# Re-timing the QKV, V and output-projection matmuls, the next batch's input split and the Q/K restacking in the hand-built timetable

A Trainium2 kernel in raw Bass, reviewed for correctness before it was run.

## The reference

~~~python
import numpy as np
import jax
import jax.numpy as jnp
def _softmax(x, axis=-1):
    return jax.nn.softmax(x, axis=axis)
def _gelu(x):
    return jax.nn.gelu(x, approximate=True)
def _silu(x):
    return jax.nn.silu(x)
def _sigmoid(x):
    return jax.nn.sigmoid(x)
def _layernorm(x, axis=-1, eps=1e-05):
    m = jnp.mean(x, axis=axis, keepdims=True)
    v = jnp.var(x, axis=axis, keepdims=True)
    return (x - m) / jnp.sqrt(v + eps)
def _scatter_add(tgt, idx, src, axis=0):
    return tgt.at[idx].add(src)
def _segment_sum(src, seg, n):
    return jax.ops.segment_sum(src, seg, n)
kernel_name = 'mk_decoder_postln_d1_seqx_r4_4ed880'
def setup_inputs(seed: int=0):
    np.random.seed(seed)
    _w = jnp.asarray
    def _rec_inputs():
        import jax
        import jax.numpy as jnp
        _rk = jax.random.key(seed)
        x = 0.0001212 + 1 * jax.random.normal(jax.random.fold_in(_rk, 1), (4, 512, 512), jnp.float32)
        _lenS = 512 - jax.random.randint(jax.random.fold_in(_rk, 7), (4,), 0, max(1, 512 // 4) + 1, jnp.int32)
        _lenS2 = 512 - jax.random.randint(jax.random.fold_in(_rk, 8), (4,), 0, max(1, 512 // 4) + 1, jnp.int32)
        _ctx_2048P = jax.random.normal(jax.random.fold_in(_rk, 11), (4, 16, 512), jnp.float32)
        _ctx_2048c = jax.random.dirichlet(jax.random.fold_in(_rk, 511), 0.3 * jnp.ones((16,), jnp.float32), (4, 512))
        _ctx_2048t = jnp.einsum('bsk,bkd->bsd', _ctx_2048c, _ctx_2048P)
        _ctx_2048t = _ctx_2048t * jax.lax.rsqrt(jnp.mean(jnp.square(_ctx_2048t)) + 1e-12) * 0.953939
        ctx_2048 = 0.000173663 + 1.0001 * (_ctx_2048t + 0.3 * jax.random.normal(jax.random.fold_in(_rk, 611), (4, 512, 512), jnp.float32))
        return (x, ctx_2048)
    x, ctx_2048 = _rec_inputs()
    def _L0_attn_setup():
        import jax, jax.numpy as jnp
        import numpy as np
        import math
        HIDDEN = 512
        NUM_HEADS = 16
        HEAD_SIZE = HIDDEN // NUM_HEADS
        BATCH = 2
        SEQ = 512
        key = jax.random.key(seed)
        k_x, k_wq, k_bq, k_wo, k_bo = jax.random.split(key, 5)
        scale_in = 1.0 / math.sqrt(HIDDEN)
        return {'x': jax.random.normal(k_x, (BATCH, SEQ, HIDDEN), dtype=jnp.float32), 'Wqkv': jax.random.normal(k_wq, (HIDDEN, 3 * HIDDEN), dtype=jnp.float32) * scale_in, 'bqkv': jax.random.normal(k_bq, (3 * HIDDEN,), dtype=jnp.float32) * 0.01, 'Wo': jax.random.normal(k_wo, (HIDDEN, HIDDEN), dtype=jnp.float32) * scale_in, 'bo': jax.random.normal(k_bo, (HIDDEN,), dtype=jnp.float32) * 0.01}
    _L0_attn_all = _L0_attn_setup()
    _L0_attn_in = {k: v for k, v in _L0_attn_all.items() if k in ('Wqkv', 'bqkv', 'Wo', 'bo')}
    del _L0_attn_all
    def _L0_xattn_setup():
        import jax, jax.numpy as jnp
        import numpy as np
        B_DIM, T_DIM, C_DIM = (16, 256, 512)
        def _wkv(w, u, k, v):
            Bn, Tn, Cn = k.shape
            NEG_INF = jnp.float32(-1e+38)
            def step(carry, kv_t):
                p, q, o = carry
                kt, vt = kv_t
                no = jnp.maximum(o, u + kt)
                A = jnp.exp(o - no)
                E = jnp.exp(u + kt - no)
                y = (A * p + E * vt) / (A * q + E)
                no2 = jnp.maximum(w + o, kt)
                A2 = jnp.exp(w + o - no2)
                E2 = jnp.exp(kt - no2)
                return ((A2 * p + E2 * vt, A2 * q + E2, no2), y)
            init = (jnp.zeros((Bn, Cn), k.dtype), jnp.zeros((Bn, Cn), k.dtype), jnp.full((Bn, Cn), NEG_INF, k.dtype))
            kT = jnp.moveaxis(k, 1, 0)
            vT = jnp.moveaxis(v, 1, 0)
            _, yT = jax.lax.scan(step, init, (kT, vT))
            return jnp.moveaxis(yT, 0, 1)
        key = jax.random.key(seed)
        k1, k2, k3, k4 = jax.random.split(key, 4)
        w = -jnp.exp(jax.random.normal(k1, (C_DIM,), jnp.float32))
        u = jax.random.normal(k2, (C_DIM,), jnp.float32)
        k = jax.random.normal(k3, (B_DIM, T_DIM, C_DIM), jnp.float32)
        v = jax.random.normal(k4, (B_DIM, T_DIM, C_DIM), jnp.float32)
        return {'B': B_DIM, 'T': T_DIM, 'C': C_DIM, 'w': w, 'u': u, 'k': k, 'v': v}
    _L0_xattn_all = _L0_xattn_setup()
    _L0_xattn_in = {k: v for k, v in _L0_xattn_all.items() if k in ('w', 'u')}
    del _L0_xattn_all
    def _L0_ffn_setup():
        import jax, jax.numpy as jnp
        import numpy as np
        ZERO_POINT = 128.0
        def _dequant(wq, scale):
            return (wq.astype(jnp.float32) - ZERO_POINT) * scale[:, None]
        key = jax.random.key(seed)
        ks = jax.random.split(key, 7)
        H, I = (512, 2048)
        B, S = (2, 512)
        hidden_state = jax.random.normal(ks[0], (B, S, H), dtype=jnp.float32)
        gate_w = jax.random.randint(ks[1], (I, H), 0, 64, dtype=jnp.int32)
        up_w = jax.random.randint(ks[2], (I, H), 0, 64, dtype=jnp.int32)
        down_w = jax.random.randint(ks[3], (H, I), 0, 64, dtype=jnp.int32)
        gate_scale = jax.random.uniform(ks[4], (I,), dtype=jnp.float32) * 0.02
        up_scale = jax.random.uniform(ks[5], (I,), dtype=jnp.float32) * 0.02
        down_scale = jax.random.uniform(ks[6], (H,), dtype=jnp.float32) * 0.02
        return {'hidden_state': hidden_state, 'gate_w': gate_w, 'gate_scale': gate_scale, 'up_w': up_w, 'up_scale': up_scale, 'down_w': down_w, 'down_scale': down_scale}
    _L0_ffn_all = _L0_ffn_setup()
    _L0_ffn_in = {k: v for k, v in _L0_ffn_all.items() if k in ('gate_w', 'gate_scale', 'up_w', 'up_scale', 'down_w', 'down_scale')}
    del _L0_ffn_all
    return {'x': x, 'ctx_2048': ctx_2048, 'L0_attn_Wqkv': _L0_attn_in['Wqkv'], 'L0_attn_bqkv': _L0_attn_in['bqkv'], 'L0_attn_Wo': _L0_attn_in['Wo'], 'L0_attn_bo': _L0_attn_in['bo'], 'L0_xattn_w': _L0_xattn_in['w'], 'L0_xattn_u': _L0_xattn_in['u'], 'L0_ffn_gate_w': _L0_ffn_in['gate_w'], 'L0_ffn_gate_scale': _L0_ffn_in['gate_scale'], 'L0_ffn_up_w': _L0_ffn_in['up_w'], 'L0_ffn_up_scale': _L0_ffn_in['up_scale'], 'L0_ffn_down_w': _L0_ffn_in['down_w'], 'L0_ffn_down_scale': _L0_ffn_in['down_scale']}
def reference(x, ctx_2048, L0_attn_Wqkv, L0_attn_bqkv, L0_attn_Wo, L0_attn_bo, L0_xattn_w, L0_xattn_u, L0_ffn_gate_w, L0_ffn_gate_scale, L0_ffn_up_w, L0_ffn_up_scale, L0_ffn_down_w, L0_ffn_down_scale):
    import jax
    import jax.numpy as jnp
    def _L0_attn_ref(x, Wqkv, bqkv, Wo, bo):
        import jax, jax.numpy as jnp
        import numpy as np
        import math
        HIDDEN = 512
        NUM_HEADS = 16
        HEAD_SIZE = HIDDEN // NUM_HEADS
        BATCH = 2
        SEQ = 512
        b, s, _ = x.shape
        kqv = x @ Wqkv + bqkv
        kqv = kqv.reshape(b, s, 3, NUM_HEADS, HEAD_SIZE)
        q = kqv[:, :, 0]
        k = kqv[:, :, 1]
        v = kqv[:, :, 2]
        scores = jnp.einsum('bsnh,btnh->bnst', k, q) / math.sqrt(HEAD_SIZE)
        ones = jnp.ones_like(scores)
        scores = jnp.triu(scores) + -10000.0 * jnp.tril(ones, k=-1)
        attn = jax.nn.softmax(scores, axis=2)
        out = jnp.einsum('bnkq,bknh->bqnh', attn, v)
        out = out.reshape(b, s, NUM_HEADS * HEAD_SIZE)
        return out @ Wo + bo
    def _L0_xattn_ref(B, T, C, w, u, k, v):
        import jax, jax.numpy as jnp
        import numpy as np
        B_DIM, T_DIM, C_DIM = (16, 256, 512)
        def _wkv(w, u, k, v):
            Bn, Tn, Cn = k.shape
            NEG_INF = jnp.float32(-1e+38)
            def step(carry, kv_t):
                p, q, o = carry
                kt, vt = kv_t
                no = jnp.maximum(o, u + kt)
                A = jnp.exp(o - no)
                E = jnp.exp(u + kt - no)
                y = (A * p + E * vt) / (A * q + E)
                no2 = jnp.maximum(w + o, kt)
                A2 = jnp.exp(w + o - no2)
                E2 = jnp.exp(kt - no2)
                return ((A2 * p + E2 * vt, A2 * q + E2, no2), y)
            init = (jnp.zeros((Bn, Cn), k.dtype), jnp.zeros((Bn, Cn), k.dtype), jnp.full((Bn, Cn), NEG_INF, k.dtype))
            kT = jnp.moveaxis(k, 1, 0)
            vT = jnp.moveaxis(v, 1, 0)
            _, yT = jax.lax.scan(step, init, (kT, vT))
            return jnp.moveaxis(yT, 0, 1)
        return _wkv(w, u, k, v)
    def _L0_ffn_ref(hidden_state, gate_w, gate_scale, up_w, up_scale, down_w, down_scale):
        import jax, jax.numpy as jnp
        import numpy as np
        ZERO_POINT = 128.0
        def _dequant(wq, scale):
            return (wq.astype(jnp.float32) - ZERO_POINT) * scale[:, None]
        Wg = _dequant(gate_w, gate_scale)
        Wu = _dequant(up_w, up_scale)
        Wd = _dequant(down_w, down_scale)
        g = jnp.einsum('bsh,ih->bsi', hidden_state, Wg)
        u = jnp.einsum('bsh,ih->bsi', hidden_state, Wu)
        h = jax.nn.silu(g) * u
        return jnp.einsum('bsi,hi->bsh', h, Wd)
    x = _layernorm(x + _L0_attn_ref(x, L0_attn_Wqkv, L0_attn_bqkv, L0_attn_Wo, L0_attn_bo), axis=-1)
    x = _layernorm(x + _L0_xattn_ref(4, 512, 512, L0_xattn_w, L0_xattn_u, x, ctx_2048), axis=-1)
    x = _layernorm(x + _L0_ffn_ref(x, L0_ffn_gate_w, L0_ffn_gate_scale, L0_ffn_up_w, L0_ffn_up_scale, L0_ffn_down_w, L0_ffn_down_scale), axis=-1)
    return x
_drawn_inputs = setup_inputs
def setup_inputs(seed=0):
    import zlib
    import numpy as np
    out = dict(_drawn_inputs(seed))
    spreads = {}
    factors = {'L0_attn_bqkv': 3.601, 'L0_attn_bo': 2.924}
    for name, (base, spread) in spreads.items():
        noise = np.random.default_rng([zlib.crc32(name.encode()), seed]).standard_normal(out[name].shape)
        drawn = base * np.exp(spread * noise) if base else spread * noise
        out[name] = jnp.asarray(drawn.astype(out[name].dtype))
    for name, factor in factors.items():
        out[name] = (out[name] * factor).astype(out[name].dtype)
    return out
~~~

## The kernel before

This version passed the check below.

Parts that the change does not touch are left out, as marked.

~~~python
from contextlib import ExitStack
import concourse.bass as bass
from concourse import mybir
ALU = mybir.AluOpType
ACT = mybir.ActivationFunctionType
F32 = mybir.dt.float32
F16 = mybir.dt.float16
BF16 = mybir.dt.bfloat16
B, S, D, NH, HD, I = 4, 512, 512, 16, 32, 2048
P = 128
T = S // P
NG = B * T
NHG = 4 * NG
IT = I // P
WS = 64.0
SC = 1.0 / (float(HD) ** 0.5 * WS * WS)
EPS = 1e-5
EOFF = {0: 0, 1: 128, 2: 384, 3: 768}
ALL = (0, 1, 2, 3, 4, 5, 6, 7)
TRI = ((2,), (1, 3), (0,))
TOFF = {0: 0, 1: 512, 3: 896, 2: 1024}
TBASE = {0: 1024, 1: 512, 2: 0}
CHUNKS = ((0, 128), (512, 640), (1024, 1536), (128, 512), (640, 1024))
PARTS = ((0, 0, 128), (1, 512, 128), (2, 1024, 512), (3, 128, 128), (3, 256, 128), (3, 384, 128), (4, 640, 128),
         (4, 768, 128), (4, 896, 128))
PART_OF = {("q", 0): 0, ("k", 0): 1, ("v", 0): 2, ("q", 1): 3, ("q", 2): 4, ("q", 3): 5, ("k", 1): 6, ("k", 2): 7,
           ("k", 3): 8}
SBANK, TBANK, GBANK = (0, 1, 2), (3, 4), (5, 6, 7)
CONSTS = ("ident", "mask", "cnt", "clip", "lt", "bv")
CONSTS2 = ("bo", "wc", "uc", "gs", "us")
PVS = 2
WKV_AT = {(0, 0): (6, 6), (0, 1): (6, 15), (0, 2): (7, 4), (0, 3): (7, 10), (1, 0): (10, 6), (1, 1): (11, 4),
          (1, 2): (12, 4), (1, 3): (13, 4)}
WKV_IN = {(2, 0): (0, 7), (2, 1): (0, 11), (2, 2): (0, 15), (2, 3): (0, 17), (3, 0): (1, 2), (3, 1): (1, 7),
          (3, 2): (1, 12), (3, 3): (1, 16)}
YT_IN = {1: ((0, 6), (0, 7), (0, 8), (0, 9)), 2: ((1, 4), (1, 5), (1, 6), (1, 7)), 3: ((2, 2), (2, 3), (2, 4), (2, 5))}
X2_IN = {1: ((0, 12), (0, 13), (0, 14), (0, 15)), 2: ((1, 12), (1, 13), (1, 14), (1, 15)), 3: ((2, 12), (2, 13), (2, 14), (2, 15))}
WO_IN, ZERO_IN = (10, 11, 12, 13), 7
COPIES_ON_DVE = ()
VCUT, WCUT, WCUT2 = 12, 3, 12
QOFF, V0, V1, U0, U1, U2, W0, W1, W2, W3 = 11, 2, 11, 3, 4, 13, 3, 12, 0, 6
EARLY, E0, YTS, ZPS, WOS, X2S = 4, 8, 2, 2, 4, 1
XLOAD, XSPLIT = (14, 15, 18, 19), (1, 2, 5, 6)
NSLOT, SP2, HOLD = (3, 1, 1, 1), 3, 11
class Timetable:
    def __init__(self):
        self.order, self.slot, self.held_back, self.place = [], 0, [], {}
        self.bank, self.before, self.unfinished = {}, {}, set()
        self.owner = {k: None for k in range(8)}
        self.turns = {k: 0 for k in range(8)}
        self.n_units, self.pool = 0, GBANK
    def add(self, *piece):
        self.place[piece] = len(self.order)
        self.order.append(piece)
    def late(self, slots, task):
        self.held_back.append((self.slot + slots, task))
        self.held_back.sort(key=lambda x: x[0])
    def tick(self):
        self.slot += 1
        while self.held_back and self.held_back[0][0] <= self.slot:
            self.held_back.pop(0)[1]()
    def flush(self, until=None):
        while self.held_back and until not in self.place:
            self.held_back.pop(0)[1]()
    def unit(self, *piece, pool=None):
        pool = pool or self.pool
        def emptied(k):
            last = self.owner[k]
            never = (2 if last in self.unfinished else 1) << 30
            return (self.place.get(EMPTIED[last[0]](*last[1:]), never) if last else -1, self.turns[k])
        k = min(pool, key=emptied)
        if self.owner[k]:
            self.flush(EMPTIED[self.owner[k][0]](*self.owner[k][1:]))
        self.n_units += 1
        self.turns[k] = self.n_units
        self.bank[piece], self.before[piece], self.owner[k] = k, self.owner[k], piece
        return k
def early(b, it):
    return b == 0 and it < EARLY
def on_dve(H, item):
    return item == 0 and H // 4 in COPIES_ON_DVE
EMPTIED = {
    "qk": lambda n, kind: ("low", n, kind),
    "v": lambda b, t: ("vtake", b, t),
    "later": lambda b: ("suf", b),
    "pv": lambda n: ("t2", n),
    "sv": lambda n: ("t1", n),
    "spread": lambda n, which: ("t3", n) if which else ("eb", n),
    "wo": lambda b, t: ("r1", b, t),
    "x1t": lambda b, c: ("ek", b, c),
    "yt": lambda b, t: ("r2", b, t),
    "x2t": lambda b, c: ("x2l", b, c),
    "gate": lambda b, it: ("aa" if early(b, it) else "th", b, it),
    "up": lambda b, it: ("hf", b, it),
    "y": lambda b, t: ("yd", b, t),
    "score": lambda H, i: ("weigh", H, i),
    "turn": lambda H, item: ("et2" if on_dve(H, item) else "et", H, item),
}
def timetable():
    tt = Timetable()
    add, late, tick = tt.add, tt.late, tt.tick
    def qk_units(n):
        def part(kind, p):
            if p == 0:
                tt.unit("qk", n, kind)
                tt.unfinished.add(("qk", n, kind))
            add("qk", n, kind, p)
            if p == 2:
                tt.unfinished.discard(("qk", n, kind))
                late(1, lambda: add("high", n, kind))
                late(2, lambda: low(kind))
        def low(kind):
            add("low", n, kind)
            add("put", n, kind)
            if kind == "k":
                late(0, lambda: add("stack", n))
        return [lambda kind=kind, p=p: part(kind, p) for kind in "qk" for p in range(3)]
    def v_units(b):
        def part(t, p):
            if p == 0:
                tt.unit("v", b, t)
                tt.unfinished.add(("v", b, t))
            add("v", b, t, p)
            if p == 2:
                tt.unfinished.discard(("v", b, t))
                late(1, lambda: add("vtake", b, t))
                if t == T - 1:
                    late(4, later)
        def later():
            tt.unit("later", b)
            add("later", b)
            late(1, lambda: add("suf", b))
        return [lambda t=t, p=p: part(t, p) for t in range(T) for p in range(3)]
    def wo_units(b):
        def part(t, p):
            if p == 0:
                tt.flush(("ol", 4 * b + 3))
                tt.unit("wo", b, t)
                tt.unfinished.add(("wo", b, t))
            add("wo", b, t, p)
            if p == 2:
                tt.unfinished.discard(("wo", b, t))
                late(1, lambda: residual(t))
        def residual(t):
            add("r1", b, t)
            if t == T - 1:
                add("rstd", 0, b, 0, T)
                late(1, lambda: add("norm", 0, b, 0, T))
        return [lambda t=t, p=p: part(t, p) for t in range(T) for p in range(3)]
    n_score, n_turn = [0], [0]
    def score(H, i):
        tt.unit("score", H, i, pool=SBANK[n_score[0] % 3:][:1])
        n_score[0] += 1
        add("score", H, i)
    def weigh(H, i):
        add("weigh", H, i)
        late(2, lambda: add("exp", H, i))
    def turn(H, item):
        tt.unit("turn", H, item, pool=TBANK[n_turn[0] % 2:][:1])
        n_turn[0] += 1
        add("turn", H, item)
        late(0, lambda: add("et2" if on_dve(H, item) else "et", H, item))
    def spread(n, which):
        tt.unit("spread", n, which)
        add("spread", n, which)
        if which == 0:
            late(1, lambda: add("eb", n))
    def normed(n, hold):
        def first():
            add("t1", n)
            add("t2", n)
        tt.unfinished.discard(("pv", n))
        late(2, first)
        return lambda: (late(1, lambda: add("t3", n)), late(1 + hold, lambda: add("oh", n)),
                        late(4 + hold, lambda: add("ol", n)))
    def wkv(b, c):
        def ek():
            if b or c:
                tt.flush(("divide", *divmod(T * b + c - 1, T), T - 1))
            add("ek", b, c)
        tt.flush(("norm", 0, b, 0, T))
        tt.unit("x1t", b, c)
        add("x1t", b, c)
        late(1, ek)
        late(2, lambda: add("scan_q", b, c))
        late(3, lambda: add("scan_p", b, c))
        for k in range(T):
            late(4 + k, lambda k=k: add("divide", b, c, k))
    def yt(b, t):
        def residual():
            add("r2", b, t)
            if t == T - 1:
                add("rstd", 1, b, 0, T)
                late(1, lambda: add("norm", 1, b, 0, T))
                if b < 2:
                    add("load_ct", 2 * b + 1)
        tt.flush(("divide", b, T - 1, T - 1))
        tt.unit("yt", b, t)
        add("yt", b, t)
        late(3, residual)
    def x2t(b, c):
        tt.flush(("norm", 1, b, 0, T))
        tt.unit("x2t", b, c)
        add("x2t", b, c)
        add("x2h", b, c)
        add("x2l", b, c)
    def gu_parts(b, it, pools):
        def part(p):
            name = "gate" if p < 2 else "up"
            if p % 2 == 0:
                tt.unit(name, b, it, pool=pools[p // 2])
                tt.unfinished.add((name, b, it))
            add(name, b, it, p % 2)
            if p % 2:
                tt.unfinished.discard((name, b, it))
            if p == 1:
                add("th", b, it)
                if early(b, it):
                    add("aa", b, it)
            if p == 3:
                add("hf", b, it)
                add("hh", b, it)
                add("hl", b, it)
        return [lambda p=p: part(p) for p in range(4)]
    def gu(b, it):
        for u in gu_parts(b, it, (ALL, ALL)):
            u()
    def y(b, t):
        tt.unit("y", b, t)
        add("y", b, t)
        add("yd", b, t)
        add("r3", b, t)
        add("rstd", 2, b, t, t + 1)
        late(1, lambda: last(b, t))
    def last(b, t):
        add("norm", 2, b, t, t + 1)
        add("out", b, t)
    add("loads")
    add("split_x", 0, 0)
    add("split_w", 0)
    for k in (1, 2, 3):
        add("split_x", 0, k)
    add("split_w", 1)
    add("scale_bqk")
    add("split_w", 2)
    for u in qk_units(0):
        u()
    tick()
    tick()
    for p in (3, 6, 4, 7, 5, 8):
        add("split_w", p)
    for u in v_units(0):
        u()
        tick()
    for i in (3, 2, 1, 0):
        score(0, i)
        weigh(0, i)
        tick()
    extra = {}
    def at(n, slot, *piece):
        extra.setdefault((n, slot), []).append(piece)
    at(1, 1, "load_second")
    at(1, 6, "small")
    at(2, WOS, "split_wo")
    for k in range(T):
        at(2, 6 + 3 * k, "load_f", "wu", k)
    for b in range(B):
        at(b + 1, 3, "load_rest", b)
        at(b + 3, 8, "add_bo", b)
    for k in range(T):
        at(3, 4 * k + ZPS, "zero", "wu", k)
    for piece, place in WKV_AT.items():
        at(*place, "wkv", *piece)
    for t in range(T):
        at(8, YTS + (14 - YTS) * t // 3, "yt", 0, t)
    for b in range(B - 1):
        for k in range(T):
            at(4 * b + 1 + XLOAD[k] // 16, XLOAD[k] % 16, "load_x", b + 1, k)
            at(4 * b + 2, XSPLIT[k], "split_x", b + 1, k)
    for k in range(T):
        at(NG - 4 + k // 2, 1, "load_f", "wg", k)
        at(NG - 4 + k // 2, 12 + k % 2, "zero", "wg", k)
        at(NG - 2, X2S + 2 * k, "x2t", 0, k)
    at(8, 0, "load_ds")
    calls = {"wkv": wkv, "yt": yt, "x2t": x2t}
    slot_turn = ((1, 2), None, (0, 0), (0, 1))
    rest = {}
    def finish(n, slot):
        g = (n + 1) % T
        s0 = NSLOT[g]
        if slot == s0:
            tt.unit("sv", n)
            add("sv", n)
            spread(n, 0)
            rest[n] = normed(n, HOLD if g == 1 and n >= T else 0)
        if slot == s0 + SP2:
            spread(n, 1)
            rest[n]()
    for n in range(NG):
        b, g = divmod(n, T)
        qs = qk_units(n + 2) if n + 2 < NG else []
        if n == 0:
            todo = [(qk_units(1), 0, 6), (qs, 9, 16)]
        elif n >= NG - 2:
            early_units = [u for it in range(EARLY) for u in gu_parts(0, it, (GBANK, GBANK))] if n == NG - 2 else early_units
            cut = EARLY * 4 * (16 - E0) // (32 - E0)
            todo = [(early_units[:cut], E0, 16)] if n == NG - 2 else [(early_units[cut:], 0, 16)]
        elif g == T - 1:
            vs = v_units(b + 1) if b + 1 < B else []
            todo = [(vs[:VCUT], V0, V1), (qs, V1, 16)]
        elif b == B - 1:
            wos = wo_units(b - 1) if g == 0 else wos
            todo = ([(qs, 4, 10), (wos[:6], 10, 16)], [(wos[6:], 3, 11), (qs, 11, 16)])[g]
        elif g == 0:
            wos = wo_units(b - 1)
            todo = [(qs, U1, U2), (wos[:WCUT], U2, 16)]
        elif g == 1 and b:
            todo = [(wos[WCUT:WCUT2], W0, W1), (qs, W1, 16)]
        elif g == 2 and b:
            todo = [(wos[WCUT2:], W2, W3), (qs, QOFF, 16)]
        else:
            todo = [(qs, QOFF, 16)]
        per = [[] for _ in range(16)]
        for units, s0, s1 in todo:
            for k, u in enumerate(units):
                per[s0 + k * (s1 - s0) // len(units)].append(u)
        for slot in range(16):
            h, k = divmod(slot, 4)
            H = 4 * n + h
            tick()
            if H + 1 < NHG:
                score(H + 1, 3 - k)
            if slot_turn[k] and H >= slot_turn[k][0]:
                turn(H - slot_turn[k][0], slot_turn[k][1])
            if n and slot == PVS:
                tt.unit("pv", n - 1)
                tt.unfinished.add(("pv", n - 1))
                add("pv", n - 1)
            if H + 1 < NHG:
                weigh(H + 1, 3 - k)
            if n:
                finish(n - 1, slot)
            for u in per[slot]:
                u()
            for what, *a in extra.get((n, slot), ()):
                if what in calls:
                    calls[what](*a)
                else:
                    add(what, *a)
                    if what == "split_wo":
                        add("load_ct", 0)
        add("emx", n)
        late(1, lambda n=n: add("expand", n))
    tt.pool = ALL
    for k in range(T):
        add("load_f", "wd", k)
    turn(NHG - 1, 2)
    tick()
    gu(0, EARLY)
    tt.unit("pv", NG - 1)
    add("pv", NG - 1)
    spread(NG - 1, 0)
    tt.unit("sv", NG - 1)
    add("sv", NG - 1)
    rest[NG - 1] = normed(NG - 1, 0)
    tick()
    spread(NG - 1, 1)
    rest[NG - 1]()
    gu(0, EARLY + 1)
    tick()
    add("load_ct", 2)
    wo3 = wo_units(B - 1)
    beside = {}
    for piece, place in WKV_IN.items():
        beside.setdefault(place, []).append(lambda piece=piece: wkv(*piece))
    for t in range(T):
        beside.setdefault((0, WO_IN[t]), []).extend(wo3[3 * t:3 * t + 3])
        for b in range(1, B):
            beside.setdefault(YT_IN[b][t], []).append(lambda b=b, t=t: yt(b, t))
            beside.setdefault(X2_IN[b][t], []).append(lambda b=b, t=t: x2t(b, t))
    for b in range(B):
        for it in range(0 if b else EARLY + 2, IT):
            gu(b, it)
            tick()
            if b == 0 and 0 <= it - ZERO_IN < IT // 2:
                add("zero", "wd", 2 * (it - ZERO_IN))
                add("zero", "wd", 2 * (it - ZERO_IN) + 1)
            for u in beside.get((b, it), ()):
                u()
            tick()
        for t in range(T):
            y(b, t)
            for u in beside.get((b, IT + t), ()):
                u()
            for _ in range(4):
                tick()
    tt.flush()
    return tt
class Waiting:
    def __init__(self, e):
        self.e, self.had = e, {}
    def wait_ge(self, sem, value):
        if self.had.get(id(sem), 0) < value:
            self.had[id(sem)] = value
            self.e.wait_ge(sem, value)
def decoder_layer(nc, xT, x, ctxT, wqkv, bqk, bv, wo, bo, wcol, ucol, gateT, gsc, upT, usc, downT, dsc,
                  cmask, ccnt, clt, out):
    with ExitStack() as ctx:
        build(nc, ctx, xT, x, ctxT, wqkv, bqk, bv, wo, bo, wcol, ucol, gateT, gsc, upT, usc, downT, dsc,
              cmask, ccnt, clt, out)
def build(nc, ctx, xT, x, ctxT, wqkv, bqk, bv, wo, bo, wcol, ucol, gateT, gsc, upT, usc, downT, dsc,
          cmask, ccnt, clt, out):
    def sb(stack, name, shape, dt):
        return stack.enter_context(nc.sbuf_tensor(name, shape, dt))
    wu = sb(ctx, "wu", [P, T, I], F16)
    woh, wol = sb(ctx, "woh", [P, T, D], F16), sb(ctx, "wol", [P, T, D], F16)
    X = [sb(ctx, f"x{b}", [P, T, D], F32) for b in range(B)]
    CT = sb(ctx, "ct", [P, T, S], F32)
    EK, EKV = (sb(ctx, n, [P, S], F32) for n in ("ek", "ekv"))
    EK2S = [sb(ctx, f"ek2_{k}", [P, S], F32) for k in (0, 1)]
    G2, C2 = (sb(ctx, n, [P, IT], F32) for n in ("g2", "c2"))
    PS, QS_ = sb(ctx, "ps", [P, S + 1], F32), sb(ctx, "qs_", [P, S + 1], F32)
    MASK, IDENT = sb(ctx, "mask", [P, S], F32), sb(ctx, "ident", [P, P], F32)
    LT = sb(ctx, "lt", [P, P + 16], F32)
    SUF = sb(ctx, "suf", [P, B, 16], F32)
    CNT, CLIP = sb(ctx, "cnt", [P, 16], F32), sb(ctx, "clip", [P, T], F32)
    BO = sb(ctx, "bo", [P, D], F32)
    DS = BO
    BQK, BV = sb(ctx, "bqk", [P, 8], F32), sb(ctx, "bv", [P, T], F32)
    WC, UC = sb(ctx, "wc", [P, T], F32), sb(ctx, "uc", [P, T], F32)
    EW, NMU, MU2 = sb(ctx, "ew", [P, T], F32), sb(ctx, "nmu", [P, T], F32), sb(ctx, "mu2", [P, T], F32)
    GS, US, GT, CC = (sb(ctx, n, [P, IT], F32) for n in ("gs", "us", "gt", "cc"))
    NT, ZP, HALF = sb(ctx, "nt", [P, 1], F32), sb(ctx, "zp", [P, 1], F32), sb(ctx, "half", [P, T], F32)
    NM, DEN, EM, D2 = (sb(ctx, n, [P, 4, 16], F32) for n in ("nm", "den", "em", "d2"))
    ST, MV = sb(ctx, "st", [P, 12, T, 6], F32), sb(ctx, "mv", [P, 12, T, 2], F32)
    VE, RS = sb(ctx, "ve", [P, 12, T], F32), sb(ctx, "rs", [P, 12, T], F32)
    with ExitStack() as a:
        WV = [sb(a, f"wv{k}", [P, T, D], F16) for k in (0, 1)]
        WQK = [[sb(a, f"wqk{g}{k}", [P, T, 2 * P], F16) for k in (0, 1)] for g in range(T)]
        QS, KS = sb(a, "qs", [P, 2, 4, S], F16), sb(a, "ks", [P, 2, 4, S], F16)
        XT = sb(a, "xt", [P, 2, S], F32)
        xh, xl = sb(a, "xh", [P, T, S], F16), sb(a, "xl", [P, T, S], F16)
        HILO = {"q": sb(a, "qhl", [P, 2, S], F16), "k": sb(a, "khl", [P, 2, S], F16)}
        VV = sb(a, "v", [P, 2, T, D], F32)
        EE = sb(a, "ee", [P, 7 * 1280], F32)
        RX, EX, EB = (sb(a, n, [P, S], F32) for n in ("rx", "ex", "eb"))
        oh, ol = sb(a, "oh", [P, T, S], F16), sb(a, "ol", [P, T, S], F16)
    with ExitStack() as f:
        wg = sb(f, "wg", [P, T, I], F16)
        RINGS = [(sb(f, f"th{k}", [P, S], F32), sb(f, f"hf{k}", [P, S], F32)) for k in (0, 1)]
        wd = sb(f, "wd", [P, IT, D], F16)
        x2h, x2l = sb(f, "x2h", [P, 2, T, S], F16), sb(f, "x2l", [P, 2, T, S], F16)
        HS = [(sb(f, f"hh{it}", [P, S], BF16), sb(f, f"hl{it}", [P, S], F16)) for it in range(IT)]
        sb(f, "pad1", [P, 7 * 256], F32)
        CT2 = sb(f, "ct2", [P, T, S], F32)
        RINGS.append((sb(f, "th2", [P, S], F32), sb(f, "hf2", [P, S], F32)))
        YS = sb(f, "ys", [P, 2, D], F32)
    CTS = [CT, CT, CT2, CT]
    E = [EE[:, k * 1280:(k + 1) * 1280] for k in range(3)]
    ET = [EE[:, (k + 3) * 1280:(k + 4) * 1280] for k in range(4)]
    STG = EE[:, 0:T * 3 * D].rearrange("p (k n) -> p k n", k=T)
    PSB = ctx.enter_context(nc.psum_tensor("psb", [P, 8, 512], F32))
    SCR = nc.dram_tensor("parts", (NG, 2, 2, P, S), F16).ap()
    xTk = xT.rearrange("(k p) t -> k p t", p=P)
    wk = wqkv.rearrange("(k p) n -> p k n", p=P)
    outT = out.rearrange("(b t p) d -> b t p d", p=P, t=T)
    WF = {"wu": (wu, upT), "wg": (wg, gateT), "wd": (wd, downT)}
    const_of = {"ident": (IDENT[:], cmask[:, S:S + P]), "mask": (MASK[:], cmask[:, 0:S]), "cnt": (CNT[:], ccnt[:, 0:16]),
                "clip": (CLIP[:], ccnt[:, 16:20]), "lt": (LT[:], clt), "bv": (BV[:], bv), "bo": (BO[:], bo),
                "wc": (WC[:], wcol), "uc": (UC[:], ucol), "gs": (GS[:], gsc), "us": (US[:], usc)}
    tt = timetable()
    bank, before = tt.bank, tt.before
    sems = {}
    def sem(name):
        if name not in sems:
            sems[name] = ctx.enter_context(nc.semaphore("s_" + name))
        return sems[name]
    count, done = {}, {}
    for name, *a in tt.order:
        if name in ("qk", "v", "wo", "gate", "up") and a[-1] != (1 if name in ("gate", "up") else 2):
            continue
        key = (name, a[0]) if name == "zero" else (name, "qk".index(a[1])) if name == "put" else name
        count[key] = count.get(key, 0) + 1
        a = a[:-1] if name in ("qk", "v", "wo", "gate", "up") else a
        done[(name, *a)] = count[key]
    def by(name, *a):
        return sem(name), done[(name, *a)]
    def by_xt(b, k):
        return sem(f"xt{k}"), 16 * (b + 1)
    def by_split_x(b, k):
        return sem(f"xl{k % 2}"), 2 * b + k // 2 + 1
    def by_put(n, kind):
        return sem(f"put{kind}"), 16 * (n + 1)
    def by_stack(n, kind):
        return sem(f"stack{kind}{n % 2}"), 64 * (n // 2 + 1)
    def by_norm(kind, b, t):
        return sem(f"norm{kind}"), 4 * b + t + 1
    def by_zero(name, k):
        return sem("zero_" + name), k + 1
    def by_consts():
        return sem("consts"), 16 * len(CONSTS)
    def by_consts2():
        return sem("consts2"), 16 * len(CONSTS2)
    def by_emptied(unit):
        last = before[unit]
        return by(*EMPTIED[last[0]](*last[1:])) if last else None
    def ring(b, it):
        z = b * IT + it
        return RINGS[z % 2 if z < EARLY else (z - EARLY) % 3]
    def ring_had(b, it):
        z = b * IT + it
        return max([k + 1 for k in range(z) if ring(0, k) is ring(b, it)], default=0)
    def split_to(p, k):
        kind, g = [key for key, q in PART_OF.items() if q == p][0]
        return WV[k][:] if kind == "v" else WQK[g][k][:, :, P * "qk".index(kind):P * "qk".index(kind) + P]
    def staged(b, k):
        return CT[:, k, :] if b == 0 and k >= 2 else XT[:, k % 2, :]
    block = ctx.enter_context(nc.Block())
    @block.tensor
    def _(e):
        pe = Waiting(e)
        def emptied(unit):
            if before[unit]:
                pe.wait_ge(*by_emptied(unit))
        def qk(n, kind, p):
            b, g = divmod(n, T)
            c0 = P * "qk".index(kind)
# ... lines 528 to 534 left out
            for k in range(T):
                mm = e.matmul(PSB[:, bk, :], wt[:, k, c0:c0 + P], xt[:, k, :], start=(p == 0 and k == 0),
                              stop=(p == 2 and k == T - 1))
            if p == 2:
                mm.then_inc(sem("qk"), 1)
        def v(b, t, p):
# ... lines 541 to 547 left out
            for k in range(T):
                mm = e.matmul(PSB[:, bk, :], xt[:, k, t * P:(t + 1) * P], wt[:, k, :],
                              start=(p == 0 and k == 0), stop=(p == 2 and k == T - 1))
            if p == 2:
                mm.then_inc(sem("v"), 1)
# ... lines 553 to 610 left out
        def wo_part(b, t, p):
# ... lines 612 to 618 left out
            for k in range(T):
                mm = e.matmul(PSB[:, bk, :], ot[:, k, t * P:(t + 1) * P], wt[:, k, :], start=(p == 0 and k == 0),
                              stop=(p == 2 and k == T - 1))
            if p == 2:
                mm.then_inc(sem("wo"), 1)
# ... lines 624 to 627 left out
        def gate_up(name, b, it, half):
# ... lines 629 to 635 left out
            for k in (2 * half, 2 * half + 1):
                for xt in (x2h, x2l):
                    mm = e.matmul(PSB[:, bk, :], wt[:, k, it * P:(it + 1) * P], xt[:, s, k, :],
                                  start=(k == 0 and xt is x2h), stop=(k == T - 1 and xt is x2l))
            if half:
                mm.then_inc(sem(name), 1)
# ... lines 642 to 691 left out
    def _(e):
        act = Waiting(e)
        def split_x(b, k):
            act.wait_ge(*by_xt(b, k))
            if b:
                act.wait_ge(*by("qk", 4 * b - 1, "k"))
                act.wait_ge(*by("v", b - 1, T - 1))
            e.activation(xh[:, k, :], staged(b, k), ACT.Copy).then_inc(sem("split_x"), 1)
        def split_w(p):
            c, a0, width = PARTS[p]
# ... lines 702 to 797 left out
        for name, *a in tt.order:
            if name == "split_x":
                split_x(*a)
            elif name == "split_w":
                split_w(*a)
# ... lines 803 to 828 left out
            elif name == "hh":
                hh(*a)
            elif name == "zero" and a[0] == "wd":
                zero(*a)
    @block.vector
    def _(e):
# ... lines 835 to 976 left out
        for name, *a in tt.order:
# ... lines 978 to 1004 left out
            elif name == "small":
                dve.wait_ge(*by_consts2())
                e.tensor_scalar(NMU[:], UC[:], 0.0, -1.0, ALU.max, ALU.mult).then_inc(sem("small"), 1)
                e.tensor_scalar(MU2[:], UC[:], 0.0, None, ALU.min).then_inc(sem("small"), 1)
                e.tensor_scalar(GT[:], GS[:], 0.5 / WS, None, ALU.mult).then_inc(sem("small"), 1)
# ... lines 1010 to 1025 left out
            elif name == "divide":
                divide(*a)
            elif name == "zero" and a[0] != "wd":
                zero(*a)
            elif name == "x2l":
# ... lines 1031 to 1040 left out
    def _(e):
        pool = Waiting(e)
        def split_x(b, k):
            pool.wait_ge(*by("split_x", b, k))
            e.tensor_tensor(xl[:, k, :], staged(b, k), xh[:, k, :], ALU.subtract).then_inc(sem(f"xl{k % 2}"), 1)
        def emx(n):
# ... lines 1047 to 1109 left out
        for name, *a in tt.order:
            if name == "split_x":
                split_x(*a)
            elif name == "emx":
                emx(*a)
# ... lines 1115 to 1142 left out
    def _(e):
        sp = Waiting(e)
        def load_x(b, k):
            if b and k >= 2:
                sp.wait_ge(*by_split_x(b, k - 2))
            elif b:
                sp.wait_ge(*by_split_x(b - 1, k if b == 1 else k + 2))
            e.dma_start(staged(b, k), xTk[k, :, b * S:(b + 1) * S]).then_inc(sem(f"xt{k}"), 16)
        def load_w(c):
            a0, a1 = CHUNKS[c]
            e.dma_start(STG[:, :, a0:a1], wk[:, :, a0:a1]).then_inc(sem(f"w{c}"), 16)
        def stack(n):
            if n >= 2:
                sp.wait_ge(*by("score", 4 * (n - 2) + 3, 0))
            for kind, dst in (("q", QS), ("k", KS)):
                sp.wait_ge(*by_put(n, kind))
                for r in range(4):
                    part = (r // 2) if kind == "q" else (r % 2)
                    e.dma_start(dst[32 * r:32 * r + 32, n % 2, :, :],
                                SCR[n, "qk".index(kind)][part].rearrange("(h p) t -> p h t",
                                                                         p=32)).then_inc(sem(f"stack{kind}{n % 2}"), 16)
        for name, *a in tt.order:
            if name == "loads":
                load_x(0, 0)
                load_w(0)
                for k in (1, 2, 3):
                    load_x(0, k)
                load_w(1)
                e.dma_start(BQK[:], bqk).then_inc(sem("bqk"), 16)
                for c in (2, 3, 4):
                    load_w(c)
                for c in CONSTS:
                    e.dma_start(*const_of[c]).then_inc(sem("consts"), 16)
            elif name == "load_x":
                load_x(*a)
            elif name == "put":
                n, kind = a
                sp.wait_ge(*by("low", n, kind))
                e.dma_start(SCR[n, "qk".index(kind)].rearrange("l f t -> f l t"),
                            HILO[kind][:]).then_inc(sem(f"put{kind}"), 16)
            elif name == "stack":
                stack(*a)
            elif name == "load_rest":
                b = a[0]
# ... lines 1187 to 1227 left out
def kernel(x, ctx_2048, L0_attn_Wqkv, L0_attn_bqkv, L0_attn_Wo, L0_attn_bo, L0_xattn_w, L0_xattn_u,
# ... lines 1229 to 1252 left out
    for name, a in ins.items():
        arrays[f"in_{name}"] = a
        args.append(nc.dram_tensor(f"in_{name}", a.shape, mybir.dt.from_np(a.dtype), kind="ExternalInput").ap())
    args.append(nc.dram_tensor("out_0", (B * S, D), F32, kind="ExternalOutput").ap())
# ... lines 1257 to 1260 left out
~~~

## The change

The change spreads the projection matmuls more evenly over each batch's four head groups. Output-projection work goes to the first two groups, V work to the last two, and QK work to the start or end of each group. For the later batches, the next batch's x is loaded and split one group earlier, so that V can start in the third group. The restacking DMA of Q and K is held until slot 13 of group n-2, so that it does not sit on the sync queue waiting for the scores that still read the buffer.

~~~diff
--- before.py
+++ after.py
@@ -36,12 +36,11 @@
 YT_IN = {1: ((0, 6), (0, 7), (0, 8), (0, 9)), 2: ((1, 4), (1, 5), (1, 6), (1, 7)), 3: ((2, 2), (2, 3), (2, 4), (2, 5))}
 X2_IN = {1: ((0, 12), (0, 13), (0, 14), (0, 15)), 2: ((1, 12), (1, 13), (1, 14), (1, 15)), 3: ((2, 12), (2, 13), (2, 14), (2, 15))}
 WO_IN, ZERO_IN = (10, 11, 12, 13), 7
 COPIES_ON_DVE = ()
-VCUT, WCUT, WCUT2 = 12, 3, 12
-QOFF, V0, V1, U0, U1, U2, W0, W1, W2, W3 = 11, 2, 11, 3, 4, 13, 3, 12, 0, 6
 EARLY, E0, YTS, ZPS, WOS, X2S = 4, 8, 2, 2, 4, 1
-XLOAD, XSPLIT = (14, 15, 18, 19), (1, 2, 5, 6)
+XLOAD = ((14, 15, 18, 19), (0, 1, 11, 12))
+XSPLIT = ((17, 18, 21, 22), (8, 9, 14, 15))
 NSLOT, SP2, HOLD = (3, 1, 1, 1), 3, 11
 class Timetable:
     def __init__(self):
         self.order, self.slot, self.held_back, self.place = [], 0, [], {}
@@ -98,8 +97,9 @@
 }
 def timetable():
     tt = Timetable()
     add, late, tick = tt.add, tt.late, tt.tick
+    begun = {}
     def qk_units(n):
         def part(kind, p):
             if p == 0:
                 tt.unit("qk", n, kind)
@@ -112,9 +112,9 @@
         def low(kind):
             add("low", n, kind)
             add("put", n, kind)
             if kind == "k":
-                late(0, lambda: add("stack", n))
+                late(max(0, begun.get(n - 2, -99) + 13 - tt.slot), lambda: add("stack", n))
         return [lambda kind=kind, p=p: part(kind, p) for kind in "qk" for p in range(3)]
     def v_units(b):
         def part(t, p):
             if p == 0:
@@ -274,10 +274,10 @@
     for t in range(T):
         at(8, YTS + (14 - YTS) * t // 3, "yt", 0, t)
     for b in range(B - 1):
         for k in range(T):
-            at(4 * b + 1 + XLOAD[k] // 16, XLOAD[k] % 16, "load_x", b + 1, k)
-            at(4 * b + 2, XSPLIT[k], "split_x", b + 1, k)
+            at(4 * b + 1 + XLOAD[b > 0][k] // 16, XLOAD[b > 0][k] % 16, "load_x", b + 1, k)
+            at(4 * b + 1 + XSPLIT[b > 0][k] // 16, XSPLIT[b > 0][k] % 16, "split_x", b + 1, k)
     for k in range(T):
         at(NG - 4 + k // 2, 1, "load_f", "wg", k)
         at(NG - 4 + k // 2, 12 + k % 2, "zero", "wg", k)
         at(NG - 2, X2S + 2 * k, "x2t", 0, k)
@@ -298,33 +298,37 @@
             rest[n]()
     for n in range(NG):
         b, g = divmod(n, T)
         qs = qk_units(n + 2) if n + 2 < NG else []
+        if g == 0 and b:
+            wos = wo_units(b - 1)
+        if g == 2 and b + 1 < B:
+            vs = v_units(b + 1)
         if n == 0:
             todo = [(qk_units(1), 0, 6), (qs, 9, 16)]
         elif n >= NG - 2:
             early_units = [u for it in range(EARLY) for u in gu_parts(0, it, (GBANK, GBANK))] if n == NG - 2 else early_units
             cut = EARLY * 4 * (16 - E0) // (32 - E0)
             todo = [(early_units[:cut], E0, 16)] if n == NG - 2 else [(early_units[cut:], 0, 16)]
-        elif g == T - 1:
-            vs = v_units(b + 1) if b + 1 < B else []
-            todo = [(vs[:VCUT], V0, V1), (qs, V1, 16)]
-        elif b == B - 1:
-            wos = wo_units(b - 1) if g == 0 else wos
-            todo = ([(qs, 4, 10), (wos[:6], 10, 16)], [(wos[6:], 3, 11), (qs, 11, 16)])[g]
         elif g == 0:
-            wos = wo_units(b - 1)
-            todo = [(qs, U1, U2), (wos[:WCUT], U2, 16)]
-        elif g == 1 and b:
-            todo = [(wos[WCUT:WCUT2], W0, W1), (qs, W1, 16)]
-        elif g == 2 and b:
-            todo = [(wos[WCUT2:], W2, W3), (qs, QOFF, 16)]
+            todo = [(qs, 1, 8), (wos[:6], 10, 16)]
+        elif n == 1:
+            todo = [(qs, 8, 16)]
+        elif g == 1:
+            todo = [(qs, 0, 6), (wos[6:], 6, 14)]
+        elif n == 2:
+            todo = [(vs[:6], 8, 16)]
+        elif n == 3:
+            todo = [(qk_units(n + 1), 0, 5), (vs[6:], 5, 11), (qs, 11, 16)]
+        elif g == 2:
+            todo = [(vs[:6], 1, 8), (qs, 8, 16)]
         else:
-            todo = [(qs, QOFF, 16)]
+            todo = [(vs[6:], 0, 7), (qs, 8, 16)]
         per = [[] for _ in range(16)]
         for units, s0, s1 in todo:
             for k, u in enumerate(units):
                 per[s0 + k * (s1 - s0) // len(units)].append(u)
+        begun[n] = tt.slot + 1
         for slot in range(16):
             h, k = divmod(slot, 4)
             H = 4 * n + h
             tick()
~~~

## The check

The check is the build for the chip, then a run in the instruction-level simulator with its race detector on. The run must end, and the outputs must be finite and agree with the reference within bounds. The ways it can end:

A. it passes
B. a data race: two accesses to the same memory (SBUF, PSUM or DRAM) that nothing orders, a PSUM bank conflict among them
C. a semaphore race: a wait that different increments can meet, or an increment or clear that is not ordered with a wait and can change what the wait sees
D. deadlock or hang: instructions wait on each other for ever, whether the build finds the cycle, the simulator stops, or the run times out
E. NaN or inf turns up in an output or on the way
F. wrong values: finite, but they differ from the reference by more than the check allows
G. a read of memory that was never written or still holds another tile's data, or an access out of bounds
H. the build refuses the kernel: no space, an operand or instruction that the hardware rules do not allow, or a check of the builder such as low-precision accumulation
I. the chip stops the program with an error

## The review, before the run

Every engine walks `tt.order`, and every visible wait takes its value from `done` or from a helper's own formula, such as those of `by_xt`, `by_split_x` and `by_put`. A move is therefore safe if each wait points at an earlier piece, and if no ordering was carried only by the old sequence.

**Coverage.** qk(1) and qk(2) run in group 0, qk(3) in 1, and qk(4) and qk(5) in 3. qk(6) to qk(15) then follow one per group in 4 to 13. v(1), v(2), v(3) fall in groups 2/3, 6/7, 10/11. wo(0), wo(1), wo(2) fall in 4/5, 8/9, 12/13. Each runs once and in order. The unused `qs` at n=2 is harmless, because creating units adds nothing. `vs` and `wos` are set before use.

**xh, xl and XT.** `split_x(b, k)` waits for `by("qk", 4 * b - 1, "k")` and `by("v", b - 1, T - 1)`.
- Batch 1: qk(3) ends at (group 1, slot 14) and the splits are at (2; 1, 2, 5, 6), as before.
- Batch 2: qk(7) occupies (5; 0–5), the splits are at (5; 8, 9, 14, 15), and v(1) ended at (3, 10).
- Batch 3 repeats this in group 9.
- `load_x(b, 2)` at slot 11 follows split 0 at slot 8, and load 3 at slot 12 follows split 1 at slot 9. The XT halves are safe.

**QS/KS.** `stack(n)` waits for `score(4(n-2)+3, 0)`, which sits at slot 11 of group n-2. The new delay targets `begun[n-2]+13`. stack(7) lands at (5, 13) and its first reader is at (6, 12). stack(4) lands at (3, 6) and its reader is at (3, 12). stack(n) and stack(n+2) share a semaphore, but the score wait separates them. No later `put` overtakes a delayed stack.

**PSUM banks 5–7.** The tight place is groups 5, 9 and 13. qk(q) fills slots 0–2, pv comes at slot 2, and sv plus spread come at slot 3. Spread takes the finished qk bank after flushing `low`. qk(k) then takes pv's bank after `normed` has discarded it from `unfinished`, flushing `eb`, `t1` and `t2`. All the producers precede in PE order. At (8, 2), yt takes sv's bank by flushing `first`, after pv has been added. At (12, 4), x1t flushes `low(14, q)`. No unit takes an unfinished bank, and no flush reaches a delayed `stack` or `later`.

**oh/ol against wo.** oh(4) is placed at (6, 0), after wo(0, 3), which now ends at slot 12 of group 5 (formerly 11). If oh waits for that wo, the wait points at an earlier piece. So this makes no cycle.

**VV.** vtake(2) now starts at (6, 4). The last readers of that half, pv(3) at (4, 2) and sv(3) at (4, 3), precede v(2) on the PE. vtake(3) against pv(7) and sv(7) is the same case. `later` and `suf` finish well before sv.

**wo and its followers.** ol(3) is at (4, 10) and wo(0) starts later in that slot. norm(0, 0) is at (5, 14) and the first wkv is at (6, 6).

**Aliased FFN buffers.** WV, WQK[0] and WQK[1] lie under wg, and their last readers end by group 11, before the loads in 12 and 13. qk(15) now ends at (13, 5), before the rings and x2l reuse that space.

**Numerics.** Pass order, dtypes and accumulation are unchanged.

**Least trusted.** v(1) now precedes qk(4), and v(2) precedes qk(8). Formerly every v(b) followed qk(4b). If the omitted prologue of `v` has no split_x or xl wait of its own and leaned on qk's, the PE would read xh/xl while ACT and Pool write them. The omitted prologues of `qk` and `v` are equally long, and `split_x` waits on both consumers separately. That suggests `v` carries its own waits, but the text shown does not prove it.

Chances: A 0.73, B 0.11, C 0.02, D 0.08, E 0.01, F 0.02, G 0.01, H 0.01, I 0.01.

Forecast: A

## The result

The version deadlocked.

~~~text
DeadlockException: Deadlock detected!
simulate(): machine quiescent with 6 timeline(s) still parked — deadlock:
  core 0 I-5507: parked on SemWait { wait: SyncWait { sync_type: semaphore, id: 121, ant_name: Some("s_spread0"), wait_mode: sem_ge_imm, wait_value: Some(4), wait_reg: None }, receive_overhead_ns: 4 }
  core 0 I-7038: parked on SemWait { wait: SyncWait { sync_type: semaphore, id: 109, ant_name: Some("s_score"), wait_mode: sem_ge_imm, wait_value: Some(73), wait_reg: None }, receive_overhead_ns: 11 }
  core 0 I-8741: parked on SemWait { wait: SyncWait { sync_type: semaphore, id: 172, ant_name: Some("s_emx"), wait_mode: sem_ge_imm, wait_value: Some(5), wait_reg: None }, receive_overhead_ns: 35 }
  core 0 I-8743: parked on DeviceAcquire { device: Engine { engine: Pool, component: WAIT_STAGE }, role: OTHER, parts: DeviceParts { mask: 65535, mode: 0 } }
  core 0 I-901: parked on SemWait { wait: SyncWait { sync_type: semaphore, id: 126, ant_name: Some("s_t1"), wait_mode: sem_ge_imm, wait_value: Some(4), wait_reg: None }, receive_overhead_ns: 12 }
  core 0 I-9413: parked on SemWait { wait: SyncWait { sync_type: semaphore, id: 105, ant_name: Some("s_low"), wait_mode: sem_ge_imm, wait_value: Some(13), wait_reg: None }, receive_overhead_ns: 0 }
  Core 0: PE waits for DVE, DVE waits for PE.
  Core 0: PE is stuck at I-901 (EventSemaphore, just before kernel.py:613): s_t1 (Sem126) is 3 and must be >= 4. DVE I-7045 (TensorScalarPtr, kernel.py:879) would add 1, but comes 7 instructions after I-7038, where DVE is stuck; 12 more instructions would add to it.
  Core 0: DVE is stuck at I-7038 (EventSemaphore, just before kernel.py:859): s_score (Sem109) is 72 and must be >= 73. PE I-911 (Matmult, kernel.py:573) would add 1, but comes 9 instructions after I-901, where PE is stuck; 183 more instructions would add to it.
  Core 0: PL is stuck at I-8741 (TensorTensor, kernel.py:1054): s_emx (Sem172) is 4 and must be >= 5. ACT I-5553 (Activation, kernel.py:742) would add 1, but comes 25 instructions after I-5507, where ACT is stuck; 11 more instructions would add to it.
  Core 0: SP is stuck at I-9413 (DMACopy, kernel.py:1185): s_low (Sem105) is 12 and must be >= 13. DVE I-7050 (TensorScalarPtr, kernel.py:848) would add 1, but comes 10 instructions after I-7038, where DVE is stuck; 19 more instructions would add to it.
  Core 0: ACT is stuck at I-5507 (EventSemaphore, just before kernel.py:747): s_spread0 (Sem121) is 3 and must be >= 4. PE I-905 (Matmult, kernel.py:613) would add 1, but comes 4 instructions after I-901, where PE is stuck; 12 more instructions would add to it.
~~~

## The repair

A later version passed the same check. Against the failing version:

~~~diff
--- before.py
+++ after.py
@@ -33,19 +33,19 @@
           (1, 2): (12, 4), (1, 3): (13, 4)}
 WKV_IN = {(2, 0): (0, 7), (2, 1): (0, 11), (2, 2): (0, 15), (2, 3): (0, 17), (3, 0): (1, 2), (3, 1): (1, 7),
           (3, 2): (1, 12), (3, 3): (1, 16)}
 YT_IN = {1: ((0, 6), (0, 7), (0, 8), (0, 9)), 2: ((1, 4), (1, 5), (1, 6), (1, 7)), 3: ((2, 2), (2, 3), (2, 4), (2, 5))}
 X2_IN = {1: ((0, 12), (0, 13), (0, 14), (0, 15)), 2: ((1, 12), (1, 13), (1, 14), (1, 15)), 3: ((2, 12), (2, 13), (2, 14), (2, 15))}
 WO_IN, ZERO_IN = (10, 11, 12, 13), 7
 COPIES_ON_DVE = ()
 EARLY, E0, YTS, ZPS, WOS, X2S = 4, 8, 2, 2, 4, 1
 XLOAD = ((14, 15, 18, 19), (0, 1, 11, 12))
-XSPLIT = ((17, 18, 21, 22), (8, 9, 14, 15))
+XSPLIT = ((17, 18, 21, 22), (9, 10, 14, 15))
 NSLOT, SP2, HOLD = (3, 1, 1, 1), 3, 11
 class Timetable:
     def __init__(self):
         self.order, self.slot, self.held_back, self.place = [], 0, [], {}
         self.bank, self.before, self.unfinished = {}, {}, set()
         self.owner = {k: None for k in range(8)}
         self.turns = {k: 0 for k in range(8)}
         self.n_units, self.pool = 0, GBANK
     def add(self, *piece):
@@ -304,31 +304,31 @@
         if g == 2 and b + 1 < B:
             vs = v_units(b + 1)
         if n == 0:
             todo = [(qk_units(1), 0, 6), (qs, 9, 16)]
         elif n >= NG - 2:
             early_units = [u for it in range(EARLY) for u in gu_parts(0, it, (GBANK, GBANK))] if n == NG - 2 else early_units
             cut = EARLY * 4 * (16 - E0) // (32 - E0)
             todo = [(early_units[:cut], E0, 16)] if n == NG - 2 else [(early_units[cut:], 0, 16)]
         elif g == 0:
-            todo = [(qs, 1, 8), (wos[:6], 10, 16)]
+            todo = [(qs, 4, 10), (wos[:6], 10, 16)]
         elif n == 1:
             todo = [(qs, 8, 16)]
         elif g == 1:
-            todo = [(qs, 0, 6), (wos[6:], 6, 14)]
+            todo = [(qs, 2, 8), (wos[6:], 8, 15)]
         elif n == 2:
             todo = [(vs[:6], 8, 16)]
         elif n == 3:
-            todo = [(qk_units(n + 1), 0, 5), (vs[6:], 5, 11), (qs, 11, 16)]
+            todo = [(qk_units(n + 1), 2, 6), (vs[6:], 6, 11), (qs, 11, 16)]
         elif g == 2:
-            todo = [(vs[:6], 1, 8), (qs, 8, 16)]
+            todo = [(vs[:6], 2, 8), (qs, 9, 16)]
         else:
-            todo = [(vs[6:], 0, 7), (qs, 8, 16)]
+            todo = [(vs[6:], 2, 8), (qs, 9, 16)]
         per = [[] for _ in range(16)]
         for units, s0, s1 in todo:
             for k, u in enumerate(units):
                 per[s0 + k * (s1 - s0) // len(units)].append(u)
         begun[n] = tt.slot + 1
         for slot in range(16):
             h, k = divmod(slot, 4)
             H = 4 * n + h
             tick()
~~~

## Which parts matter

Each of these was run through the same check:

- only the part of the repair at lines 42 to 42 (from `XSPLIT = ((17, 18, 21, 22), (8, 9, 14, 15))`) of the failing version: deadlocked, as before
- only the part of the repair at lines 313 to 313 (from `todo = [(qs, 1, 8), (wos[:6], 10, 16)]`) of the failing version: passed the check
- only the part of the repair at lines 317 to 317 (from `todo = [(qs, 0, 6), (wos[6:], 6, 14)]`) of the failing version: deadlocked, as before
- only the part of the repair at lines 321 to 325 (from `todo = [(qk_units(n + 1), 0, 5), (vs[6:], 5, 11), (qs, 11, 16)]`) of the failing version: deadlocked, as before

## Why

**The fault.** The group-0 line `todo = [(qs, 1, 8), (wos[:6], 10, 16)]` starts the QK matmuls of group n+2 too early. The banks from `GBANK = (5, 6, 7)` then run out at slot 3 of that group, and `Timetable.unit` hands out a bank that nothing already placed will empty.

**Where `spread` sits.** `finish(n - 1, slot)` computes `g = (n + 1) % T` from its own argument, so `NSLOT` is indexed by the current group's position. With `NSLOT = (3, 1, 1, 1)`, groups 4, 8 and 12 place `sv` and `spread` 0 at slot 3. The other groups place them at slot 1, except group 0, for which `if n` skips `finish`.

**Group 4, slot by slot.** Six QK parts over slots 1 to 8 fall at `1 + k * 7 // 6`, which is slots 1, 2, 3, 4, 5, 6.
- Slot 1: part 0 of qk(6, q) takes a bank and enters `unfinished`.
- Slot 2: pv(3) takes a second bank and enters `unfinished`. Part 1 of qk(6, q) follows.
- Slot 3: `finish` runs before `for u in per[slot]`, so part 2 of qk(6, q) is not placed yet. `sv` takes the third bank.
- `spread(3, 0)` then chooses. qk(6, q) and pv(3) each score `2 << 30`. sv(3) is not in `unfinished` and t1(3) is not placed, so it scores `1 << 30` and wins.

`unit` calls `flush` for t1(3). That piece is not in `held_back` either, because `rest[n] = normed(...)` comes after `spread(n, 0)`. `flush` empties the list and returns with no complaint. t1(3) is queued afterwards by `late(2, first)`, due at slot 5.

**The cycle.** In timetable order: spread(3, 0) at slot 3 on PE, score(18, 3) at slot 4 on PE, weigh(18, 3) at slot 4 on DVE, t1(3) at slot 5 on DVE.
- PE at spread(3, 0) waits for t1(3), later in DVE's order.
- DVE stands at weigh(18, 3), before t1(3). It waits for score(18, 3), which comes after the spread on PE.

The report matches. `s_t1` is 3 and must be 4, the value of t1(3). The PE matmul just behind the wait would add to `s_spread0`. `s_score` is 72 and must be 73. Each H has four scores, so the 73rd is (18, 3), placed at H = 17, group 4, slot 4. ACT waits on `s_spread0` 4, SP on `s_low` 13 (low(6, q)) and Pool on `s_emx` 5. The tool puts the missing increments behind the stuck PE, DVE and ACT, so these are consequences.

The spread body is left out. The `t1` wait must still be the bank wait. In the version that passed, spread(n, 0) also always precedes t1(n), so a data dependence on t1(n) would have hung there too.

**The repair.** `(qs, 4, 10)` on that line puts the first QK part at slot 4, after `sv` and `spread`. At slot 3 pv(3) is the only bank owner that is unfinished, and the last earlier QK release, low(5, k), was due at slot 1. Both `sv` and `spread` get banks whose release is placed before them. This restores the order of the old code, which began at slot 4 (`U1`, and 4 for the last batch). That line alone passed, and the same line covers groups 8 and 12.

The `XSPLIT` change alone, line 317 alone and lines 321 to 325 alone each still deadlocked. Line 313 alone passed without them, so they are not needed to clear this deadlock, and the evidence does not settle why they were changed.

It is a cure of this schedule: the cycle is gone. The weakness in `unit` remains. An assertion after `flush` that the release piece is in `place` would catch the next case of this kind when the timetable is generated (not run).

## On a chip

Yes, it would hang on a chip. The Trainium skill's architecture overview says that the engines run their own instruction streams and synchronise only through semaphores, so the two crossed waits in the printed order would never be met. Its page on debugging hangs names an unsatisfiable set of semaphore waits as a cause of a hang. No chip run is shown.

## The review in hindsight

The review went to the right place, the banks, but worked out the wrong groups: "The tight place is groups 5, 9 and 13. qk(q) fills slots 0–2, pv comes at slot 2, and sv plus spread come at slot 3. Spread takes the finished qk bank after flushing `low`."

It paired the QK slots of the `g == 1` groups with the `NSLOT[0]` slot. `g = (n + 1) % T` inside `finish`, called with `n - 1`, gives slot 1 for groups 5, 9 and 13. Slot 3 belongs to groups 4, 8 and 12. There `(qs, 1, 8)` puts the three q parts at slots 1, 2 and 3, and the third part follows `finish` within the slot, so the QK bank is not finished.

The conclusion "No unit takes an unfinished bank" also tested the wrong property. sv(3) is not in `unfinished`, yet its release t1(3) was neither placed nor held back. Following `emptied(k)` with scores `2 << 30`, `2 << 30` and `1 << 30`, then seeing that `flush` ends silently and that `rest[n] = normed(...)` comes after `spread(n, 0)`, would have shown the misplaced release from printed code. The same slip shows where yt at (8, 2) is said to take sv's bank: sv(7) comes only at slot 3.

The least-trusted place it named, the prologue of `v`, played no part.

## What to carry to other kernels

When work is moved in a static schedule that also assigns buffers, list the owner of every buffer at each allocation and check that the chosen owner's release is already placed, not merely that the owner counts as finished. Check what the allocator does when no such buffer exists, since a fallback that returns silently can turn a shortage into a cycle of waits. Compute slot positions afresh for each kind of group, including the order of calls within one slot.
